# A change to a kernel

A Trainium2 kernel in raw Bass. Each change is traced through the code before it is run; then its result is given, and at the end why.

## The inputs

The reference program's inputs, by name, type and shape:

~~~text
r_user_feature: float32 [2048, 128]
r_item_feature: float32 [2048, 128]
r_user_tag: float32 [2048, 512]
r_item_tag: float32 [2048, 512]
L0_rec_user_idx: int32 [2048]
L0_rec_item_idx: int32 [2048]
L0_rec_W_user: float32 [10, 128]
L0_rec_b_user: float32 [10]
L0_rec_W_item: float32 [10, 128]
L0_rec_b_item: float32 [10]
L0_rec_E_user_tag: float32 [512, 5]
L0_rec_E_item_tag: float32 [512, 5]
L0_rec_g1: float32 [10]
L0_rec_be1: float32 [10]
L0_rec_g2: float32 [10]
L0_rec_be2: float32 [10]
L0_rec_W1: float32 [64, 30]
L0_rec_b1: float32 [64]
L0_rec_W2: float32 [32, 64]
L0_rec_b2: float32 [32]
L0_rec_W3: float32 [1, 32]
L0_rec_b3: float32 [1]
~~~

## The kernel

This version passes the check below.

~~~python
from contextlib import ExitStack
import numpy as np
import concourse.bass as bass
from concourse import mybir
P = 128
F32 = mybir.dt.float32
BF16 = mybir.dt.bfloat16
FP16 = mybir.dt.float16
I32 = mybir.dt.int32
U32 = mybir.dt.uint32
ALU = mybir.AluOpType
ACT = mybir.ActivationFunctionType
AX_X = mybir.AxisListType.X
EPS = 1e-5
TAG_SCALE = 0.1
B = 2048
NTAG = 512
DU = 10
DT = 5
H1, H2 = 64, 32
G = 4
GW = P // G
C = B // (G * P)
KT = NTAG // P
HALVES = 2
TPH = B // HALVES // P
SENT = 8
ROW_USER, ROW_UTAG, ROW_ITEM, ROW_ITAG = 0, DU, DU + DT, 2 * DU + DT
WARM = 6
NFEAT = 2 * (DU + DT)
WU = 0
WI = WU + DU
EU = WI + DU
EI = EU + KT * DT
W1 = EI + KT * DT
W2 = W1 + H1
W3 = W2 + H2
VB1, VB2, VB3 = W3 + 1, W3 + 2, W3 + 3
VBIAS, VGAM, VBET, VADD = VB3 + 1, VB3 + 2, VB3 + 3, VB3 + 4
VBLK = VADD + 1
NPACK = VBLK + 1
def utag_pieces(c):
    return [(0, 2), (2, 3), (3, 4)] if c == C - 1 else [(0, 2), (2, 4)]
def build(nc, user, item, utag, itag, pack, out):
    fills = [("feat", w, h, a) for w in range(2) for h in range(HALVES) for a in range(TPH // G)]
    copier = ["act", "dve"] * (len(fills) // 2)
    ALL = range(G)
    for what in ((0, 0), (0, 1), "index 0", (0, 2), (0, 3), (1, 0), (1, 1), "index 1", (1, 2), (1, 3),
                 (2, 0), (2, 1), "index 2", (2, 2), (2, 3), (3, 0), "index 3", (3, 1), (3, 2)):
        if isinstance(what, str):
            fills.append(("index", int(what[-1])))
            copier.append("dve")
        else:
            fills.append(("tag",) + what + (ALL,))
            copier.append("act")
    fills += [("tag", C - 1, KT - 1, range(0, G // 2)), ("tag", C - 1, KT - 1, range(G // 2, G))]
    copier += ["act", "dve"]
    with ExitStack() as ctx:
        def sb(name, shape, dt):
            return ctx.enter_context(nc.sbuf_tensor(name, shape, dt))
        def psum(name):
            return ctx.enter_context(nc.psum_tensor(name, [P, 512], F32))
        def sem(name):
            return ctx.enter_context(nc.semaphore(name))
        par = sb("par", [P, NPACK], F32)
        feat = [sb("user_rows", [P, HALVES, TPH, P], F32), sb("item_rows", [P, HALVES, TPH, P], F32)]
        featT = [sb("userT", [P, B], F32), sb("itemT", [P, B], F32)]
        itags = sb("itags", [P, C, G, NTAG + SENT], F32)
        utags = sb("utags", [P, C, G, NTAG], F32)
        utagT = sb("utagT", [P, C, KT, G * P], F32)
        ident = sb("ident", [P, P], F32)
        ident16 = sb("ident16", [P, P], FP16)
        gfold = sb("gfold", [P, GW], F32)
        gmean = sb("gmean", [P, G, GW], F32)
        row_i = sb("row_i", [P, 1], I32)
        row = sb("row", [P, 1], F32)
        ones8 = sb("ones8", [P, 8], F32)
        w_feat = [sb("w_user", [P, GW], F32), sb("w_item", [P, GW], F32)]
        e_ut = sb("e_ut", [P, KT, GW], F32)
        e_it = sb("e_it", [P, 3, GW], BF16)
        e_rest = sb("e_rest", [P, 2, KT * DT], F32)
        pick = sb("pick", [P, G, GW], F32)
        w1 = sb("w1", [P, 2, P], F32)
        w2 = sb("w2", [P, 2 * GW], F32)
        w3 = sb("w3", [P, G], F32)
        idx8 = sb("idx8", [P, C, G, 8], U32)
        lohi = sb("lohi", [P, 2, C, G], U32)
        lohi16 = sb("lohi16", [P, 2, C, G], FP16)
        onehot = sb("onehot", [P, C, G * P], BF16)
        mask = sb("mask", [P, C, P], F32)
        looked = sb("looked", [P, C, P], F32)
        stats6 = sb("stats6", [P, 2, 6], F32)
        mv = sb("mv", [P, 2], F32)
        mean_bias = sb("mean_bias", [P, 1], F32)
        dev = sb("dev", [P, 1], F32)
        dev2 = sb("dev2", [P, 1], F32)
        less_mean = sb("less_mean", [P, 1], F32)
        eps = sb("eps", [P, 1], F32)
        std = sb("std", [P, 1], F32)
        rstd = sb("rstd", [P, 1], F32)
        gain = sb("gain", [P, 1], F32)
        scale = sb("scale", [P, 1], F32)
        shift = sb("shift", [P, 1], F32)
        fin = sb("fin", [P, C, P], F32)
        h1 = sb("h1", [P, 2, P], F32)
        h2 = sb("h2", [P, P], F32)
        y = sb("y", [G, C, P], F32)
        ps_t = [psum(f"ps_t{i}") for i in range(4)]
        ps_z = [psum("ps_z0"), psum("ps_z1")]
        ps_x = psum("ps_x")
        ps_m = psum("ps_m")
        par_in = sem("par_in")
        feat_in = [[sem(f"user_in{h}") for h in range(HALVES)], [sem(f"item_in{h}") for h in range(HALVES)]]
        itag_in = [[sem(f"itag_in{c}_{h}") for h in range(2)] for c in range(C)]
        utag_in = [[sem(f"utag_in{c}_{k}") for k, _ in utag_pieces(c)] for c in range(C)]
        ident_ready = sem("ident_ready")
        out_done = sem("out_done")
        pool_chain = sem("pool_chain")
        consts_ready = sem("consts_ready")
        weights_ready = sem("weights_ready")
        layers_ready = sem("layers_ready")
        gmean_ready = sem("gmean_ready")
        esplit_ready = sem("esplit_ready")
        turned = sem("turned")
        kept_act = sem("kept_act")
        kept_dve = sem("kept_dve")
        feat_summed = sem("feat_summed")
        mean_summed = sem("mean_summed")
        var_summed = sem("var_summed")
        eps_ready = sem("eps_ready")
        bn_done = sem("bn_done")
        std_ready = sem("std_ready")
        table_in = sem("table_in")
        factors_ready = sem("factors_ready")
        idx_ready = sem("idx_ready")
        mask_ready = sem("mask_ready")
        block_rows = sem("block_rows")
        looked_ready = sem("looked_ready")
        z_ready = sem("z_ready")
        fin_ready = sem("fin_ready")
        l1_done = sem("l1_done")
        h1_act = sem("h1_act")
        h1_dve = sem("h1_dve")
        l2_done = sem("l2_done")
        h2_ready = sem("h2_ready")
        l3_done = sem("l3_done")
        y_ready = sem("y_ready")
        def kept(n):
            return {"act": kept_act, "dve": kept_dve}[copier[n]], copier[:n + 1].count(copier[n])
        def keep(eng_copy, n):
            src = ps_t[n % 4]
            if fills[n][0] == "feat":
                _, w, h, a = fills[n]
                dst = featT[w][:, h * (B // HALVES):(h + 1) * (B // HALVES)]
                dst = dst.rearrange("f (p t) -> f t p", t=TPH)[:, a * G:(a + 1) * G, :]
                return eng_copy(dst, src[:, :].rearrange("f (t p) -> f t p", t=G))
            _, c, k, groups = fills[n]
            cols = slice(groups.start * P, groups.stop * P)
            return eng_copy(utagT[:, c, k, cols], src[:, cols])
        def l1_of(c, a):
            return ps_x[:, 2 * P:3 * P] if c == C - 1 and a == 1 else ps_m[:, a * P:(a + 1) * P]
        l2_out, l3_out = ps_m[:, 2 * P:3 * P], ps_m[0:G, 3 * P:4 * P]
        block = ctx.enter_context(nc.Block())
        @block.sync
        def _(sp):
            sp.dma_start(par[:], pack).then_inc(par_in, 16)
            for w, src in enumerate((user, item)):
                for h in range(HALVES):
                    rows = src[h * (B // HALVES):(h + 1) * (B // HALVES), :]
                    sp.dma_start(feat[w][:, h, :, :], rows.rearrange("(p t) d -> p t d", t=TPH)
                                 ).then_inc(feat_in[w][h], 16)
            for kind, c in (("i", 0), ("u", 0), ("i", 1), ("u", 1), ("i", 2), ("u", 2), ("i", 3), ("u", 3)):
                rows = slice(c * G * P, (c + 1) * G * P)
                if kind == "i":
                    src = itag[rows, :].rearrange("(g p) d -> p g d", g=G)
                    for h in range(2):
                        gs = slice(h * G // 2, (h + 1) * G // 2)
                        sp.dma_start(itags[:, c, gs, 0:NTAG], src[:, gs, :]).then_inc(itag_in[c][h], 16)
                else:
                    src = utag[rows, :].rearrange("(g p) d -> p g d", g=G)
                    for i, (k0, k1) in enumerate(utag_pieces(c)):
                        ds = slice(k0 * P, k1 * P)
                        sp.dma_start(utags[:, c, :, ds], src[:, :, ds]).then_inc(utag_in[c][i], 16)
            for c in range(C):
                sp.wait_ge(y_ready, c + 1)
                sp.dma_start(out[c * G * P:(c + 1) * G * P, :].rearrange("(g p) o -> g (p o)", g=G),
                             y[:, c, :]).then_inc(out_done, 16)
            sp.wait_ge(out_done, 16 * C)
        @block.gpsimd
        def _(pool):
            nc.gpsimd.memset(ident[:], 0.0).then_inc(pool_chain, 1)
            nc.gpsimd.memset(ident16[:], 0.0).then_inc(pool_chain, 1)
            pool.wait_ge(pool_chain, 1)
            nc.gpsimd.affine_select(out=ident[:], in_=ident[:], compare_op=ALU.not_equal, fill=1.0, base=0,
                                    pattern=[[-1, P]], channel_multiplier=1).then_inc(ident_ready, 1)
            pool.wait_ge(pool_chain, 2)
            nc.gpsimd.affine_select(out=ident16[:], in_=ident16[:], compare_op=ALU.not_equal, fill=1.0, base=0,
                                    pattern=[[-1, P]], channel_multiplier=1).then_inc(consts_ready, 1)
            nc.gpsimd.iota(row_i[:], pattern=[[0, 1]], base=0, channel_multiplier=1).then_inc(consts_ready, 1)
            nc.gpsimd.memset(ones8[:], 1.0).then_inc(consts_ready, 1)
            nc.gpsimd.memset(itags[:, :, :, NTAG:NTAG + SENT], 1.0).then_inc(consts_ready, 1)
            for t in (w_feat[0], w_feat[1], e_ut):
                last = nc.gpsimd.memset(t[:], 0.0)
            last.then_inc(pool_chain, 1)
            pool.wait_ge(pool_chain, 3)
            pool.wait_ge(par_in, 16)
            nc.gpsimd.tensor_copy(w_feat[0][:, ROW_USER:ROW_USER + DU], par[:, WU:WU + DU])
            nc.gpsimd.tensor_copy(w_feat[1][:, ROW_ITEM:ROW_ITEM + DU], par[:, WI:WI + DU])
            nc.gpsimd.tensor_copy(e_ut[:, :, ROW_UTAG:ROW_UTAG + DT],
                                  par[:, EU:EU + KT * DT].rearrange("p (k d) -> p k d", k=KT)
                                  ).then_inc(weights_ready, 1)
        @block.tensor
        def _(pe):
            def turn(n):
                if n >= 4:
                    pe.wait_ge(*kept(n - 4))
                bank = ps_t[n % 4]
                if fills[n][0] == "feat":
                    _, w, h, a = fills[n]
                    pe.wait_ge(feat_in[w][h], 16)
                    for g in range(G):
                        last = nc.tensor.transpose(bank[:, g * P:(g + 1) * P], feat[w][:, h, a * G + g, :], ident[:])
                elif fills[n][0] == "index":
                    _, c = fills[n]
                    pe.wait_ge(idx_ready, c + 1)
                    if c >= 1:
                        pe.wait_ge(looked_ready, c)
                    for g in range(G):
                        nc.tensor.matmul(ps_x[g * GW:(g + 1) * GW, 0:P], lohi16[:, 1, c, g:g + 1].to_broadcast([P, GW]),
                                         ident16[:], start=True, stop=True)
                    for g in range(G):
                        last = nc.tensor.matmul(bank[:, g * P:(g + 1) * P],
                                                lohi16[:, 0, c, g:g + 1].to_broadcast([P, P]),
                                                ident16[:], start=True, stop=True)
                else:
                    _, c, k, groups = fills[n]
                    pe.wait_ge(utag_in[c][[k0 <= k < k1 for k0, k1 in utag_pieces(c)].index(True)], 16)
                    for g in groups:
                        last = nc.tensor.transpose(bank[:, g * P:(g + 1) * P], utags[:, c, g, k * P:(k + 1) * P],
                                                   ident[:])
                last.then_inc(turned, 1)
            def z_of(c, g):
                return ps_z[c % 2][g * GW:(g + 1) * GW, (c // 2) * P:(c // 2 + 1) * P]
            def feature_products(w, half):
                for a in range(TPH // G):
                    pe.wait_ge(*kept((w * HALVES + half) * (TPH // G) + a))
                for c in range(half * C // 2, (half + 1) * C // 2):
                    for g in range(G):
                        last = nc.tensor.matmul(z_of(c, g), w_feat[w][:],
                                                featT[w][:, (c * G + g) * P:(c * G + g + 1) * P],
                                                start=(w == 0 and c < 2), stop=False, skip_group_check=True)
                return last
            def look_up(c):
                pe.wait_ge(*kept(fills.index(("index", c))))
                for part in range(3):
                    for g in range(G):
                        last = nc.tensor.matmul(ps_x[g * GW:(g + 1) * GW, P:2 * P], e_it[:, part, :],
                                                onehot[:, c, g * P:(g + 1) * P],
                                                start=(part == 0), stop=(part == 2))
                last.then_inc(block_rows, 1)
            def pick_block(c, last=False):
                pe.wait_ge(looked_ready, c + 1)
                if c >= 2:
                    pe.wait_ge(fin_ready, c - 1)
                mm = nc.tensor.matmul(ps_z[c % 2][:, (c // 2) * P:(c // 2 + 1) * P],
                                      pick[:].rearrange("p g f -> p (g f)"), looked[:, c, :],
                                      start=False, stop=last, skip_group_check=True)
                if last:
                    mm.then_inc(z_ready, 1)
            def tag_products(c, block=None, last=False):
                if c >= 2:
                    pe.wait_ge(fin_ready, c - 1)
                for n, what in enumerate(fills):
                    if what[:2] != ("tag", c) or block not in (None, what[2]):
                        continue
                    _, _, k, groups = what
                    pe.wait_ge(*kept(n))
                    for g in groups:
                        mm = nc.tensor.matmul(z_of(c, g), e_ut[:, k, :], utagT[:, c, k, g * P:(g + 1) * P],
                                              start=False, stop=(last and k == KT - 1), skip_group_check=True)
                if last:
                    mm.then_inc(z_ready, 1)
            def layer1(c):
                pe.wait_ge(fin_ready, c + 1)
                if c >= 1:
                    pe.wait_ge(y_ready, c)
                for a in range(2):
                    last = nc.tensor.matmul(l1_of(c, a), w1[:, a, :], fin[:, c, :], start=True, stop=True)
                    if a == 0 and c == C - 1:
                        last.then_inc(l1_done, 1)
                last.then_inc(l1_done, 1)
            def layer2(c):
                pe.wait_ge(h1_act, c + 1)
                for a in range(2):
                    if a == 1 and c == C - 1:
                        pe.wait_ge(h1_dve, 1)
                    last = nc.tensor.matmul(l2_out[a * 2 * H2:(a + 1) * 2 * H2, :], w2[:], h1[:, a, :],
                                            start=True, stop=True)
                last.then_inc(l2_done, 1)
            def layer3(c):
                pe.wait_ge(h2_ready, c + 1)
                nc.tensor.matmul(l3_out, w3[:], h2[:], start=True, stop=True).then_inc(l3_done, 1)
            at = [0]
            def turns(count):
                for n in range(at[0], at[0] + count):
                    turn(n)
                at[0] += count
            pe.wait_ge(ident_ready, 1)
            for _ in range(WARM):
                nc.tensor.matmul(ps_m[:, 0:P], ident[:], ident[:], start=True, stop=True)
            turns(5)
            pe.wait_ge(weights_ready, 1)
            feature_products(0, 0)
            turns(1)
            feature_products(0, 1)
            turns(2)
            feature_products(1, 0)
            feature_products(1, 1).then_inc(feat_summed, 1)
            turns(1)
            pe.wait_ge(gmean_ready, 1)
            pe.wait_ge(bn_done, 1)
            over_groups = gmean[:].rearrange("p g f -> p (g f)")
            nc.tensor.matmul(ps_m[:, 0:1], over_groups, mv[:, 0:1], start=True, stop=True).then_inc(mean_summed, 1)
            turns(1)
            pe.wait_ge(consts_ready, 4)
            turns(1)
            pe.wait_ge(bn_done, 3)
            nc.tensor.matmul(ps_m[:, 0:1], over_groups, dev2[:, 0:1], start=True, stop=True).then_inc(var_summed, 1)
            turns(2)
            pe.wait_ge(esplit_ready, 1)
            look_up(0)
            tag_products(0)
            pe.wait_ge(layers_ready, 1)
            pick_block(0, last=True)
            pe.wait_ge(std_ready, 1)
            turns(1)
            layer1(0)
            turns(2)
            layer2(0)
            turns(1)
            layer3(0)
            turns(1)
            look_up(1)
            tag_products(1)
            pick_block(1, last=True)
            turns(1)
            layer1(1)
            turns(2)
            layer2(1)
            turns(1)
            layer3(1)
            turns(1)
            look_up(2)
            tag_products(2)
            pick_block(2, last=True)
            turns(1)
            layer1(2)
            turns(1)
            layer2(2)
            turns(1)
            look_up(3)
            layer3(2)
            turns(1)
            tag_products(3, 0)
            pick_block(3)
            turns(2)
            tag_products(3, 1)
            tag_products(3, 2)
            tag_products(3, 3, last=True)
            layer1(3)
            layer2(3)
            layer3(3)
        @block.scalar
        def _(act):
            act.wait_ge(eps_ready, 1)
            nc.scalar.activation(std[:], eps[:], ACT.Sqrt).then_inc(table_in, 1)
            def keeps(*what):
                for n, f in enumerate(fills):
                    if copier[n] == "act" and f[:len(what)] == what:
                        act.wait_ge(turned, n + 1)
                        keep(nc.scalar.copy, n).then_inc(kept_act, 1)
            def features(c):
                act.wait_ge(factors_ready, 2)
                act.wait_ge(z_ready, c + 1)
                nc.scalar.activation(fin[:, c, :], ps_z[c % 2][:, (c // 2) * P:(c // 2 + 1) * P], ACT.Identity,
                                     bias=shift[:], scale=scale[:]).then_inc(fin_ready, 1)
            def hidden1(c):
                both = 1 if c == C - 1 else 2
                act.wait_ge(l1_done, c + 1)
                nc.scalar.activation(h1[:, 0:both, :].rearrange("p a n -> p (a n)"), ps_m[:, 0:both * P], ACT.Relu,
                                     bias=par[:, VB1:VB1 + 1]).then_inc(h1_act, 1)
            def hidden2(c):
                act.wait_ge(l2_done, c + 1)
                nc.scalar.activation(h2[:], l2_out, ACT.Relu,
                                     bias=par[:, VB2:VB2 + 1]).then_inc(h2_ready, 1)
            def output(c):
                act.wait_ge(l3_done, c + 1)
                nc.scalar.activation(y[:, c, :], l3_out, ACT.Relu,
                                     bias=par[0:G, VB3:VB3 + 1]).then_inc(y_ready, 1)
            keeps("feat")
            keeps("tag", 0, 0)
            keeps("tag", 0, 1)
            act.wait_ge(var_summed, 1)
            act.wait_ge(table_in, 1)
            nc.scalar.activation(std[:], ps_m[:, 0:1], ACT.Sqrt, bias=eps[:]).then_inc(std_ready, 1)
            keeps("tag", 0, 2)
            keeps("tag", 0, 3)
            features(0)
            keeps("tag", 1, 0)
            hidden1(0)
            keeps("tag", 1, 1)
            hidden2(0)
            keeps("tag", 1, 2)
            output(0)
            keeps("tag", 1, 3)
            features(1)
            keeps("tag", 2, 0)
            hidden1(1)
            keeps("tag", 2, 1)
            hidden2(1)
            keeps("tag", 2, 2)
            output(1)
            keeps("tag", 2, 3)
            features(2)
            keeps("tag", 3, 0)
            hidden1(2)
            hidden2(2)
            keeps("tag", 3, 1)
            output(2)
            keeps("tag", 3, 2)
            keeps("tag", 3, 3)
            for step in (features, hidden1, hidden2, output):
                step(3)
        @block.vector
        def _(dve):
            chain = sem("dve_chain")
            count = [0]
            def link(ins):
                count[0] += 1
                ins.then_inc(chain, 1)
                dve.wait_ge(chain, count[0])
            nc.vector.memset(eps[:], EPS).then_inc(eps_ready, 1)
            link(nc.vector.memset(e_it[:], 0.0))
            dve.wait_ge(par_in, 16)
            e = par[:, EI:EI + KT * DT]
            part = [e_it[:, i, 0:KT * DT] for i in range(3)]
            link(nc.vector.tensor_copy(part[0], e))
            link(nc.vector.tensor_tensor(e_rest[:, 0], e, part[0], ALU.subtract))
            link(nc.vector.tensor_copy(part[1], e_rest[:, 0]))
            link(nc.vector.tensor_tensor(e_rest[:, 1], e_rest[:, 0], part[1], ALU.subtract))
            nc.vector.tensor_copy(part[2], e_rest[:, 1]).then_inc(esplit_ready, 1)
            for t in (w1, w2, w3, pick):
                last = nc.vector.memset(t[:], 0.0)
            link(last)
            for g in range(G):
                q = slice(g * GW, (g + 1) * GW)
                nc.vector.tensor_copy(w1[q, g // 2, (g % 2) * H1:(g % 2 + 1) * H1], par[q, W1:W1 + H1])
                nc.vector.tensor_copy(w3[q, g:g + 1], par[q, W3:W3 + 1])
            for a in range(2):
                q = slice(a * H1, (a + 1) * H1)
                nc.vector.tensor_copy(w2[q, a * H2:(a + 1) * H2], par[q, W2:W2 + H2])
            dve.wait_ge(ident_ready, 1)
            blocks = ident[:].rearrange("p (g f) -> p g f", g=G)[:, :, 0:KT * DT]
            nc.vector.tensor_reduce(pick[:, :, ROW_ITAG:ROW_ITAG + DT], blocks.rearrange("p g (k d) -> p g d k", k=KT),
                                    AX_X, ALU.add).then_inc(layers_ready, 1)
            dve.wait_ge(consts_ready, 4)
            link(nc.vector.tensor_copy(row[:], row_i[:]))
            link(nc.vector.tensor_reduce(gfold[:], ident[:].rearrange("p (g f) -> p f g", g=G), AX_X, ALU.add))
            for g in range(G):
                last = nc.vector.tensor_scalar(gmean[:, g, :], gfold[:], 1.0 / G, None, ALU.mult)
            last.then_inc(gmean_ready, 1)
            def keeps(*what):
                for n, f in enumerate(fills):
                    if copier[n] == "dve" and f[:len(what)] == what:
                        dve.wait_ge(turned, n + 1)
                        keep(nc.vector.tensor_copy, n).then_inc(kept_dve, 1)
            def group_statistics():
                dve.wait_ge(feat_summed, 1)
                nc.vector.bn_stats(stats6[:, 0, :], ps_z[0][:, 0:2 * P])
                link(nc.vector.bn_stats(stats6[:, 1, :], ps_z[1][:, 0:2 * P]))
                nc.vector.bn_aggr(mv[:], stats6[:]).then_inc(bn_done, 1)
            def batch_mean():
                dve.wait_ge(bn_done, 1)
                dve.wait_ge(mean_summed, 1)
                link(nc.vector.tensor_tensor(dev[:], mv[:, 0:1], ps_m[:, 0:1], ALU.subtract))
                nc.vector.scalar_tensor_tensor(out=dev2[:], in0=dev[:], scalar=dev[:], in1=mv[:, 1:2],
                                               op0=ALU.mult, op1=ALU.add).then_inc(bn_done, 1)
                nc.vector.tensor_tensor(mean_bias[:], par[:, VBIAS:VBIAS + 1], ps_m[:, 0:1],
                                        ALU.add).then_inc(bn_done, 1)
                dve.wait_ge(bn_done, 3)
                link(nc.vector.tensor_tensor(less_mean[:], par[:, VBIAS:VBIAS + 1], mean_bias[:], ALU.subtract))
            def norm_factors():
                dve.wait_ge(std_ready, 1)
                link(nc.vector.reciprocal(rstd[:], std[:]))
                link(nc.vector.tensor_tensor(gain[:], rstd[:], par[:, VGAM:VGAM + 1], ALU.mult))
                nc.vector.scalar_tensor_tensor(out=shift[:], in0=less_mean[:], scalar=gain[:],
                                               in1=par[:, VBET:VBET + 1], op0=ALU.mult,
                                               op1=ALU.add).then_inc(factors_ready, 1)
                nc.vector.tensor_tensor(scale[:], gain[:], par[:, VADD:VADD + 1], ALU.add).then_inc(factors_ready, 1)
            def find_index(c, h):
                dve.wait_ge(itag_in[c][h], 16)
                for g in range(h * G // 2, (h + 1) * G // 2):
                    last = nc.vector.max_index(idx8[:, c, g, :], ones8[:], itags[:, c, g, :])
                if h == 0:
                    return
                link(last)
                nc.vector.tensor_scalar(lohi[:, 0, c, :], idx8[:, c, :, 0], P - 1, None, ALU.bitwise_and)
                link(nc.vector.tensor_scalar(lohi[:, 1, c, :], idx8[:, c, :, 0], P.bit_length() - 1, KT - 1,
                                             ALU.logical_shift_right, ALU.bitwise_and))
                nc.vector.tensor_copy(lohi16[:, :, c, :], lohi[:, :, c, :]).then_inc(idx_ready, 1)
            def masks(c):
                n = fills.index(("index", c))
                dve.wait_ge(turned, n + 1)
                nc.vector.tensor_scalar(mask[:, c, :], ps_x[:, 0:P], par[:, VBLK:VBLK + 1], None,
                                        ALU.is_equal).then_inc(mask_ready, 1)
                nc.vector.tensor_scalar(onehot[:, c, :], ps_t[n % 4][:, :], row[:, 0:1], None,
                                        ALU.is_equal).then_inc(kept_dve, 1)
            def keep_block(c):
                dve.wait_ge(mask_ready, c + 1)
                dve.wait_ge(block_rows, c + 1)
                nc.vector.tensor_tensor(looked[:, c, :], mask[:, c, :], ps_x[:, P:2 * P],
                                        ALU.mult).then_inc(looked_ready, 1)
            def hidden1_half():
                dve.wait_ge(l1_done, C + 1)
                nc.vector.tensor_scalar(h1[:, 1, :], l1_of(C - 1, 1), par[:, VB1:VB1 + 1], 0.0,
                                        ALU.add, ALU.max).then_inc(h1_dve, 1)
            keeps("feat")
            find_index(0, 0)
            group_statistics()
            find_index(0, 1)
            batch_mean()
            masks(0)
            norm_factors()
            keep_block(0)
            find_index(1, 0)
            find_index(1, 1)
            masks(1)
            find_index(2, 0)
            keep_block(1)
            find_index(2, 1)
            masks(2)
            find_index(3, 0)
            keep_block(2)
            find_index(3, 1)
            masks(3)
            keep_block(3)
            keeps("tag", 3)
            hidden1_half()
def _pack(i):
    p = np.zeros((P, NPACK), np.float32)
    p[:, WU:WU + DU] = i["L0_rec_W_user"].T
    p[:, WI:WI + DU] = i["L0_rec_W_item"].T
    for k in range(KT):
        p[:, EU + k * DT:EU + (k + 1) * DT] = i["L0_rec_E_item_tag"][k * P:(k + 1) * P]
        p[:, EI + k * DT:EI + (k + 1) * DT] = i["L0_rec_E_user_tag"][k * P:(k + 1) * P]
    for g in range(G):
        o = g * GW
        p[o:o + NFEAT, W1:W1 + H1] = i["L0_rec_W1"].T
        p[o:o + H2, W3:W3 + 1] = i["L0_rec_W3"].T
        p[o:o + H2, VB2] = i["L0_rec_b2"]
        for row, b, gam, bet in ((ROW_USER, "b_user", "g1", "be1"), (ROW_ITEM, "b_item", "g2", "be2")):
            p[o + row:o + row + DU, VBIAS] = i["L0_rec_" + b]
            p[o + row:o + row + DU, VGAM] = i["L0_rec_" + gam]
            p[o + row:o + row + DU, VBET] = i["L0_rec_" + bet]
        p[o + ROW_UTAG:o + ROW_UTAG + DT, VADD] = TAG_SCALE
        p[o + ROW_ITAG:o + ROW_ITAG + DT, VADD] = 1.0
    for a in range(2):
        p[a * H1:(a + 1) * H1, W2:W2 + H2] = i["L0_rec_W2"].T
        p[a * H1:(a + 1) * H1, VB1] = i["L0_rec_b1"]
    p[:, VB3] = i["L0_rec_b3"][0]
    p[:, VBLK] = np.arange(P) % GW // DT
    return p
def kernel(**inputs):
    import concourse.bacc as _bacc
    from concourse.bass_utils import run_bass_kernel_spmd as _run
    i = {k: np.asarray(v) for k, v in inputs.items()}
    arrays = {
        "user": np.ascontiguousarray(i["r_user_feature"]),
        "item": np.ascontiguousarray(i["r_item_feature"]),
        "utag": np.ascontiguousarray(i["r_user_tag"]),
        "itag": np.ascontiguousarray(i["r_item_tag"]),
        "pack": _pack(i),
    }
    nc = _bacc.Bacc("TRN2", target_bir_lowering=False, num_devices=1)
    args = [nc.dram_tensor(n, a.shape, F32, kind="ExternalInput").ap() for n, a in arrays.items()]
    out = nc.dram_tensor("out", (B, 1), F32, kind="ExternalOutput").ap()
    build(nc, *args, out)
    r = _run(nc, [arrays], core_ids=[0])
    return r.results[0]["out"]
~~~

## The check

Each version is built for the chip and then run in the instruction-level simulator with its race detector on. The run must end, and the outputs must be finite and agree with the reference within bounds. A version can fail by a data race, a semaphore race, a deadlock, NaN or inf, wrong values, a read of memory that it has not written, or a refusal by the build. The simulator fills memory that was never written with NaN and refuses most reads of bytes that still belong to an earlier tile.

## Change 1, to the kernel above

~~~diff
--- before.py
+++ after.py
@@ -282,8 +282,12 @@
                     mm.then_inc(z_ready, 1)
             def layer1(c):
                 pe.wait_ge(fin_ready, c + 1)
-                if c >= 1:
-                    pe.wait_ge(y_ready, c)
+                if c < C - 1:
+                    if c >= 1:
+                        pe.wait_ge(y_ready, c)
+                else:
+                    pe.wait_ge(h1_act, c)
+                    pe.wait_ge(looked_ready, C)
                 for a in range(2):
                     last = nc.tensor.matmul(l1_of(c, a), w1[:, a, :], fin[:, c, :], start=True, stop=True)
                     if a == 0 and c == C - 1:
@@ -291,6 +295,8 @@
                 last.then_inc(l1_done, 1)
             def layer2(c):
                 pe.wait_ge(h1_act, c + 1)
+                if c >= 1:
+                    pe.wait_ge(h2_ready, c)
                 for a in range(2):
                     if a == 1 and c == C - 1:
                         pe.wait_ge(h1_dve, 1)
@@ -299,6 +305,8 @@
                 last.then_inc(l2_done, 1)
             def layer3(c):
                 pe.wait_ge(h2_ready, c + 1)
+                if c >= 1:
+                    pe.wait_ge(y_ready, c)
                 nc.tensor.matmul(l3_out, w3[:], h2[:], start=True, stop=True).then_inc(l3_done, 1)
             at = [0]
             def turns(count):
@@ -353,21 +361,19 @@
             look_up(2)
             tag_products(2)
             pick_block(2, last=True)
-            turns(1)
+            turns(2)
             layer1(2)
-            turns(1)
-            layer2(2)
-            turns(1)
+            turns(2)
             look_up(3)
-            layer3(2)
-            turns(1)
             tag_products(3, 0)
-            pick_block(3)
             turns(2)
             tag_products(3, 1)
+            pick_block(3)
             tag_products(3, 2)
             tag_products(3, 3, last=True)
+            layer2(2)
             layer1(3)
+            layer3(2)
             layer2(3)
             layer3(3)
         @block.scalar
@@ -387,10 +393,14 @@
             def hidden1(c):
                 both = 1 if c == C - 1 else 2
                 act.wait_ge(l1_done, c + 1)
+                if c >= 1:
+                    act.wait_ge(l2_done, c)
                 nc.scalar.activation(h1[:, 0:both, :].rearrange("p a n -> p (a n)"), ps_m[:, 0:both * P], ACT.Relu,
                                      bias=par[:, VB1:VB1 + 1]).then_inc(h1_act, 1)
             def hidden2(c):
                 act.wait_ge(l2_done, c + 1)
+                if c >= 1:
+                    act.wait_ge(l3_done, c)
                 nc.scalar.activation(h2[:], l2_out, ACT.Relu,
                                      bias=par[:, VB2:VB2 + 1]).then_inc(h2_ready, 1)
             def output(c):
@@ -424,9 +434,7 @@
             features(2)
             keeps("tag", 3, 0)
             hidden1(2)
-            hidden2(2)
             keeps("tag", 3, 1)
-            output(2)
             keeps("tag", 3, 2)
             keeps("tag", 3, 3)
             for step in (features, hidden1, hidden2, output):
@@ -522,8 +530,18 @@
                                         ALU.mult).then_inc(looked_ready, 1)
             def hidden1_half():
                 dve.wait_ge(l1_done, C + 1)
+                dve.wait_ge(l2_done, C - 1)
                 nc.vector.tensor_scalar(h1[:, 1, :], l1_of(C - 1, 1), par[:, VB1:VB1 + 1], 0.0,
                                         ALU.add, ALU.max).then_inc(h1_dve, 1)
+            def hidden2(c):
+                dve.wait_ge(l2_done, c + 1)
+                dve.wait_ge(l3_done, c)
+                nc.vector.tensor_scalar(h2[:], l2_out, par[:, VB2:VB2 + 1], 0.0,
+                                        ALU.add, ALU.max).then_inc(h2_ready, 1)
+            def output(c):
+                dve.wait_ge(l3_done, c + 1)
+                nc.vector.tensor_scalar(y[:, c, :], l3_out, par[0:G, VB3:VB3 + 1], 0.0,
+                                        ALU.add, ALU.max).then_inc(y_ready, 1)
             keeps("feat")
             find_index(0, 0)
             group_statistics()
@@ -545,7 +563,9 @@
             masks(3)
             keep_block(3)
             keeps("tag", 3)
+            hidden2(2)
             hidden1_half()
+            output(2)
 def _pack(i):
     p = np.zeros((P, NPACK), np.float32)
     p[:, WU:WU + DU] = i["L0_rec_W_user"].T
~~~

### Trace

1. The diff, hunk by hunk.
- `layer1`: c=3 drops `y_ready >= 3` and waits on `h1_act >= 3` and `looked_ready >= 4`. It writes `ps_m[:,0:128]` and `ps_x[:,256:384]`.
- `layer2`: adds `h2_ready >= c`. It writes `ps_m[:,256:384]`.
- `layer3`: adds `y_ready >= c`. It writes `ps_m[0:4,384:512]`.
- PE tail: turns regrouped, `pick_block(3)` after `tag_products(3, 1)`, `layer2(2)` and `layer3(2)` moved around `layer1(3)`.
- ACT: `hidden1` adds `l2_done >= c`, `hidden2` adds `l3_done >= c`; the c=2 calls of `hidden2` and `output` are removed.
- DVE: `hidden1_half` adds `l2_done >= 3`; new `hidden2` and `output` run for c=2, touching `h2`, `y`, `ps_m`, `h2_ready` and `y_ready`.

2. Turn count. `fills` holds 8 + 19 + 2 = 29 entries. Turns 0..22 precede the changed tail. The new tail does `turns(2)` for 23 and 24, `turns(2)` for 25 and 26, `turns(2)` for 27 and 28. The sum is 29, and every fill is produced before its products.

3. Does any turn wait on something later in PE order? Turn 24 is index 3: `kept(20)` is the onehot of `masks(2)`, `idx_ready >= 4` comes from `find_index(3, 1)`, and `looked_ready >= 3` from `keep_block(2)`, which needs `look_up(2)`, already issued. Turn 27 needs `kept(23)`, an ACT copy made before `hidden1(2)`. Turn 28 needs `kept(24)`, the `masks(3)` onehot. Turns 25 and 26 need ACT copies 21 and 22. No cycle.

4. Does the tail deadlock? PE `layer2(2)` needs `h1_act` 3 from `hidden1(2)`, whose inputs are `l1_done` 3 and `l2_done` 2. `layer1(3)` needs `fin_ready` 4, from `features(3)` after `z_ready` 4. `z_ready` 4 is raised by `tag_products(3, 3, last=True)`, before `layer2(2)`. `layer3(2)` needs `h2_ready` 3 from DVE `hidden2(2)`, which needs `l2_done` 3. `layer2(3)` needs `h1_act` 4 and `h1_dve` 1; DVE reaches `hidden1_half` after `hidden2(2)`, with `l1_done` 5 and `l2_done` 3 available. `layer3(3)` needs `y_ready` 3 from DVE `output(2)`. All are reachable.

5. Can two engines' increments of one semaphore be confused? `h2_ready`: ACT raises 1 and 2, DVE 3, ACT 4. ACT `hidden2(3)` waits `l3_done >= 3`, and `layer3(2)` waits `h2_ready >= 3`, so the fourth follows the third. DVE's third waits `l3_done >= 2`, which follows ACT's second. `y_ready`: DVE's third follows `l3_done` 3, whose matmul waited `y_ready >= 2`; ACT's fourth follows `l3_done` 4, whose matmul waited `y_ready >= 3`. The increments are ordered.

6. SBUF buffers. `h1[:,0,:]` is rewritten by `hidden1(3)` after `l2_done` 3, when `layer2(2)` has read it. `h1[:,1,:]` is covered by `dve.wait_ge(l2_done, C - 1)`. `h2` is rewritten at c=2 after `l3_done` 2 and at c=3 after `l3_done` 3. `y[:,2,:]` is written once and stored after `y_ready` 3. Each is closed at byte level.

7. New DVE operands. `tensor_scalar` with one PSUM input, a `[P,1]` pointer scalar in SBUF and an immediate 0.0, writing fp32 SBUF, matches the form in `hidden1_half`. The `[0:G]` slice of `par` matches the four output partitions. `h2_out = max(x + b, 0)` equals Relu with bias.

8. `ps_z[1]` accumulation: moving `pick_block(3)` between tag products only reorders additions; none has `start`, `looked_ready` 4 still precedes it, and `z_ready` 4 still lands after all of them on PE, whose matmuls complete in order. `tag_products(3, 0)` still waits for `fin_ready >= 2`, so `features(1)` has left that bank.

9. `ps_x` at `layer1(3)`: the last DVE readers there are `masks(3)` and `keep_block(3)`. `pe.wait_ge(looked_ready, C)` closes this, and the bank is quiet when columns 256:384 are written.

10. `ps_m` is one tensor of 512 fp32 columns, one 2 KiB bank, holding layers 1, 2 and 3. Byte ranges are disjoint, but the Trainium skill's PSUM page says two engines touching one bank and quadrant at the same time raise `PSUM_COLLISION`, even at disjoint columns and even for two reads; it asks for guarding by bank × quadrant. Question: is each reader of `ps_m` ordered with the next PE write to that bank?
- `layer2(2)` raises `l2_done` 3. DVE `hidden2(2)` then reads `ps_m[:,256:384]`.
- The next PE work is `layer1(3)`, writing `ps_m[:,0:128]` on all partitions. Its waits are `fin_ready >= 4`, `h1_act >= 3`, `looked_ready >= 4`.
- `fin_ready` 4 is ACT's `features(3)`, gated by `z_ready` 4, raised before `layer2(2)`. `h1_act` 3 and `looked_ready` 4 are also older than `hidden2(2)`.
None of the three implies `h2_ready` 3. Before the change the read was ACT's, ahead of `features(3)`, and both `fin_ready >= 4` and the deleted `y_ready >= 3` covered this bank. The pair is unordered and in the same bank and quadrants.

11. Is the clash only theoretical in time? ACT may run `features(3)` while PE runs `layer2(2)`, so `layer1(3)` can start close to `l2_done` 3, exactly when DVE starts its read. Overlap is plausible.

12. Further pairs in `ps_m`. ACT `hidden1(3)` reads columns 0:128 after `l1_done` 4 and `l2_done` 3, unordered with DVE `hidden2(2)` reading 256:384. PE `layer3(2)`, after `h2_ready` 3 and `y_ready` 2, writes `ps_m[0:4,384:512]` with no wait for `h1_act` 4, so it meets ACT `hidden1(3)` in quadrant 0. `layer2(3)` waits `h1_act` 4, `h2_ready` 3 and `h1_dve` 1, but not `y_ready` 3; DVE `output(2)` reads `ps_m[0:4,384:512]` after `hidden1_half`, unordered with the second half's write and all the more with the first. The first half covers partitions 0..63, which include quadrant 0.

13. Weighing: deadlock, semaphore order, SBUF reuse, shapes and accumulation close. The finding is the shared `ps_m` bank, where the new waits protect column ranges but not the bank. The earliest pair is `layer1(3)` against DVE `hidden2(2)`; several follow. The forecast is a race report in the form of a PSUM bank conflict; the remaining doubt is whether accesses at disjoint columns get reported.

Verdict before the run: it fails with a data race (chance of passing: 17 in 100).

### Result

The version failed with a data race.

~~~text
PsumBankConflict: PSUM bank conflict (core 0): PE WRITE(ps_m) and the earlier DVE READ(ps_m) both use PSUM bank 7, partitions 0-31, and nothing orders them: the earlier instruction is DVE instruction #85 and engine PE is only synchronized with DVE instructions through #84.
Prior Instruction I-767 : DVE TensorScalarPtr wait:S[l3_done]>=2 out=[dt.float32@h2_set:[[128, 128], [1, 128]]] in=[dt.float32@ps_m_set+256:[[512, 128], [1, 128]], dt.float32@par_set+158:[[165, 128], [1, 1]], 0] op0=AluOpType.add reverse0=False op1=AluOpType.max reverse1=False apply_transpose=False is_tensor_scalar_addr=False is_scalar_tensor_tensor=False is_tensor_tensor_scan=False negate_second_output=False  update:S[h2_ready]++1
Current Instruction I-528 :  PE Matmult wait:S[looked_ready]>=4 out=[dt.float32@ps_m_set:[[512, 128], [1, 128]]] in=[dt.float32@fin_set+384:[[512, 128], [1, 128]], dt.float32@w1_set:[[256, 128], [1, 128]]] start_tensor_calc=True stop_tensor_calc=True tile_size=(128, 128) tile_position=(0, 0)  update:S[l1_done]++1
~~~

## Trying a fix

Steps 10 and 12 found it: I-528 is `layer1(3)`, I-767 DVE `hidden2(2)`, bank 7. PE needs `h2_ready` 3 there; step 12's pairs need `h1_act` 4 before `layer3(2)` and `y_ready` 3 before `layer2(3)`. Waits in PE also order ACT and DVE through `l1_done`, `l3_done` and `l2_done`.

~~~diff
--- before.py
+++ after.py
@@ -288,4 +288,5 @@
                 else:
                     pe.wait_ge(h1_act, c)
+                    pe.wait_ge(h2_ready, c)
                     pe.wait_ge(looked_ready, C)
                 for a in range(2):
@@ -298,4 +299,5 @@
                 if c >= 1:
                     pe.wait_ge(h2_ready, c)
+                    pe.wait_ge(y_ready, c)
                 for a in range(2):
                     if a == 1 and c == C - 1:
@@ -374,4 +376,5 @@
             layer2(2)
             layer1(3)
+            pe.wait_ge(h1_act, C)
             layer3(2)
             layer2(3)
~~~

Each PE write to `ps_m` now follows every earlier ACT or DVE read of that bank, and each reader follows the other engine through PE. The risk is a wait cycle, but `h2_ready` 3 needs only `layer2(2)`, `h1_act` 4 only `layer1(3)`, and `y_ready` 3 only `layer3(2)` and `hidden1_half`, all fed by earlier PE work. Later increments of these semaphores remain ordered, so a pass is likely. Chance of passing: 92 in 100.

The patched version passed the check.

The run confirms that the conflict is gone and the waits form no cycle; the patched version was not run on a chip. The patch cures the fault by ordering. It gives up overlap: `hidden2(2)` with `layer1(3)`, `hidden1(3)` with `layer3(2)`, `output(2)` with `layer2(3)`. No hunk was tested alone. In the forecast, "needs only" is false: `h2_ready` 3 also needs `l3_done` 2, `h1_act` 4 also `l2_done` 3. Both are raised by PE work that comes before the new waits, so they add no cycle.

## Why change 1 failed

The deciding rule is the one on the Trainium skill's PSUM page: guard PSUM by bank × quadrant, not by address, so disjoint columns of `ps_m` protect nothing. In the passing kernel ACT made the read that moved to DVE, and `fin_ready >= 4` and `y_ready >= 3` both held `layer1(3)` behind it.

By that page a chip raises `PSUM_COLLISION` when the two accesses overlap, and a colliding read mostly gets wrong data. This was not run on a chip.

The trace in hindsight. The forecast was right. Step 10 decided it and named the reported pair. The result settles the doubt in step 13: disjoint columns of one bank are reported.

Steps 2 and 4 hold as well: the turns add up to 29, and the tail does not deadlock.

The further pairs of step 12 are not in the message, which names only one conflict. The patched version orders them through PE. Of the last pair only the first half of `layer2(3)`, partitions 0..63, shared quadrant 0 with `output(2)`; the second half covers 64..127.

To carry over. When a change moves PSUM readers to another engine and replaces one broad wait by several narrow ones, list every access to the bank and check that each cross-engine pair in a shared bank × quadrant is ordered, even where the columns are disjoint.
